# A change to a kernel

A Trainium2 kernel in raw Bass. Each change is traced through the code before it is run; then its result is given, and at the end why.

## The inputs

From the reference program:

~~~python
kernel_name = 'mk_flamingo_gated_d2_seqx_r4_f7f0a2'
~~~

The reference program's inputs, by name, type and shape:

~~~text
x: float32 [8, 256, 256]
ctx_1024: float32 [8, 120, 256]
mask_Bx1x1xS2_ff0: float32 [8, 1, 1, 120]
g_xattn: float32 [2]
g_ffn: float32 [2]
L0_xattn_Wq: float32 [256, 256]
L0_xattn_bq: float32 [256]
L0_xattn_Wk: float32 [256, 256]
L0_xattn_bk: float32 [256]
L0_xattn_Wv: float32 [256, 256]
L0_xattn_bv: float32 [256]
L0_xattn_Wo: float32 [256, 256]
L0_xattn_bo: float32 [256]
L0_ffn_router_w: float32 [256, 8]
L0_ffn_w_gate: float32 [8, 256, 688]
L0_ffn_w_up: float32 [8, 256, 688]
L0_ffn_w_down: float32 [8, 688, 256]
L1_xattn_Wq: float32 [256, 256]
L1_xattn_bq: float32 [256]
L1_xattn_Wk: float32 [256, 256]
L1_xattn_bk: float32 [256]
L1_xattn_Wv: float32 [256, 256]
L1_xattn_bv: float32 [256]
L1_xattn_Wo: float32 [256, 256]
L1_xattn_bo: float32 [256]
L1_ffn_router_w: float32 [8, 256]
L1_ffn_w1_all: float32 [8, 256, 256]
L1_ffn_w2_all: float32 [8, 256, 256]
~~~

## The kernel

This version passes the check below. Parts that the changes do not touch are left out, as marked.

~~~python
from contextlib import ExitStack
import concourse.bass as bass
from concourse import mybir
F32 = mybir.dt.float32
BF16 = mybir.dt.bfloat16
I32 = mybir.dt.int32
U32 = mybir.dt.uint32
ALU = mybir.AluOpType
ACT = mybir.ActivationFunctionType
X = mybir.AxisListType.X
P = 128
NEG = -1000000000.0
def need(eng, sem, value):
    if not isinstance(value, int) or value > 0:
        eng.wait_ge(sem, value)
def apart(eng, passed, *waits):
    for sem, v in waits:
        need(eng, sem, v)
    if any(not isinstance(v, int) for _, v in waits):
        eng.sem_inc(passed, 1)
def flamingo_kernel(nc, x, ctx_rows, mask, g_xattn, g_ffn, attn_w, attn_b, router_w, experts, out):
    NB, S, D = x.shape
    K = ctx_rows.shape[1]
    H = 16
    DH = D // H
    HP = P // DH
    KT = D // P
    NT = NB * S // P
    QT = S // P
    NU = NT
    Q4 = 32
    NE = router_w[0].shape[1]
    TOPK = 2
    HID = [experts[0][0].shape[2], experts[1][0].shape[2]]
# ... lines 35 to 46 stand in the diff
            return es.enter_context(nc.sbuf_tensor(name, shape, dt))
        def sem(name):
            return es.enter_context(nc.semaphore(name))
        x_sb = sb("x_sb", [P, NT, D])
        w_all = sb("w_all", [P, NE * EW[0]])
        w_att = sb("w_att", [P, 4, KT, D])
# ... lines 53 to 57 left out
        bv = sb("bv", [P, D])
# ... lines 59 to 64 left out
        kv_at = (NE - 1) * EW[0]
        kT_all = w_all[:, kv_at:kv_at + NB * KT * K].rearrange("p (b m k) -> p b m k", b=NB, m=KT)
        v_early = sb("v_early", [P, 2, HP, 3, DH])
        v_late = w_all[:, kv_at + NB * KT * K:kv_at + NB * KT * K + (NB - 2) * HP * 3 * DH].rearrange(
            "p (b g s d) -> p b g s d", b=NB - 2, g=HP, s=3)
        q_flat = sb("q_flat", [P, 2 * KT * 2 * S])
        qT = q_flat[:, :].rearrange("p (f m e s) -> p f m e s", f=2, m=KT, e=2)
        ctx_sb = q_flat[:, 0:NB * D].rearrange("p (b d) -> p b d", b=NB)
# ... lines 73 to 79 stand in the diff
        mT = share[:, 3328:3456]
# ... lines 81 to 93 stand in the diff
        ctx_q = sb("ctx_q", [P, 2, 2 * (P + DH)])
        recT = sb("recT", [P, 2, 2, 4])
        st1 = sb("st1", [P, 2, QT, 6])
        mv1 = sb("mv1", [P, 2, QT, 2])
        ve1 = sb("ve1", [P, 2, QT])
        rstd1 = sb("rstd1", [P, 2, QT])
        nm1 = sb("nm1", [P, 2, QT])
        st2 = sb("st2", [P, QT, 6])
        mv2 = sb("mv2", [P, QT, 2])
# ... lines 103 to 110 stand in the diff
        rk = share[:, 3888:3904].rearrange("p (t e) -> p t e", t=2)
        prod = share[:, 3904:3936].rearrange("p (t k e) -> p t k e", t=2, k=TOPK)
        idxf = share[:, 3936:3940].rearrange("p (t k) -> p t k", t=2)
        top8 = sb("top8", [P, NT, 8])
# ... lines 115 to 132 stand in the diff
        hmask = sb("hmask", [P, HP])
        emask = sb("emask", [P, 2])
# ... lines 135 to 139 left out
        eR = sb("eR", [P, NE])
        thr = sb("thr", [P, NT])
        jrow = sb("jrow", [P, MAX_BLOCKS])
        lower = sb("lower", [P, NE, NE])
        mhalf = sb("mhalf", [P, QT])
        ps = es.enter_context(nc.psum_tensor("ps", [P, 8, 512], F32))
# ... lines 146 to 153 left out
        L_b1 = sem("layer1_value_biases_loaded")
        L_ctx = [sem(f"ctx_loaded{h}") for h in range(2)]
# ... lines 156 to 164 stand in the diff
        C_mf = sem("mask_rows_zeroed")
        C_v = sem("consts_vector")
# ... lines 167 to 176 left out
        p_pv = [sem(f"ctx_psum_half{h}") for h in range(2)]
# ... lines 178 to 190 left out
        d_r1, d_mask, d_rk, d_slot, d_cum = (sem(n) for n in ("route_step", "mask_ready", "rank_read", "slots_ready", "cum_ready"))
        d_r2 = sem("route2_step")
        d_f = sem("final_route_step")
# ... lines 194 to 199 left out
        f_exp = sem("top_exp_ready")
        b_x, b_up, b_h, b_hT, b_y = (sem(n) for n in ("blkT_psum", "up_psum", "h_used", "hT_psum", "y_psum"))
# ... lines 202 to 208 stand in the diff
        def value_rows(b):
            return v_early[0:K, b, :, :, :] if b < 2 else v_late[0:K, b - 2, :, :, :]
# ... lines 211 to 213 left out
        def run_blocks(eng, l, step):
            for j in range(U3 + 1):
                step(j, j % U3, (j - 1) // U3, j == 0, False)
            with eng.Fori(1, (MAX_BLOCKS - U3) // U3) as i:
                for u in range(U3):
                    step(U3 * i + (1 + u), (1 + u) % U3, i, False, False)
            for j in (MAX_BLOCKS - 2, MAX_BLOCKS - 1):
# ... lines 221 to 241 left out
        def _(sp):
# ... lines 243 to 258 left out
            sp.dma_start(bv[:, :], v_b.unsqueeze(0).to_broadcast([P, D])).then_inc(L_vr, 16)
            sp.dma_start(x_sb[:, 2:4, :], xv[:, 2:4, :]).then_inc(L_x[1], 16)
            load_ctx(1)
            load_wo(0)
            sp.dma_start(bo[:, :], o_b.unsqueeze(0).to_broadcast([P, D])).then_inc(L_gates, 16)
            sp.dma_start(wr[:, 0, :, :], router_w[0].rearrange("(k p) n -> p k n", p=P)).then_inc(L_vr, 16)
            for i, (a, z) in enumerate(((4, 8), (8, 16))):
                sp.dma_start(x_sb[:, a:z, :], xv[:, a:z, :]).then_inc(L_x[i + 2], 16)
            q_b, k_b, v_b, o_b = attn_b[1]
            sp.dma_start(bq[:, 1, :], q_b).then_inc(L_small1, 16)
            sp.dma_start(bk[:, 1, :], k_b).then_inc(L_small1, 16)
            sp.dma_start(wr[:, 1, :, :], router_w[1].rearrange("(k p) n -> p k n", p=P)).then_inc(L_small1, 16)
            for l in range(2):
                for e in range(NE):
                    sp.wait_ge(p_o, NU * l + min(1 + 2 * e, NU - 2))
                    if l == 0 and e == NE - 2:
                        sp.wait_ge(p_k, 4)
                        sp.wait_ge(p_v, NB)
# ... lines 277 to 301 stand in the diff
                    load_att(1, 1, L_wk)
                    load_att(1, 0, L_wq)
                    load_att(1, 2, L_wv)
# ... lines 305 to 316 stand in the diff
                sp.dma_start(ov[:, b, :, :], x_sb[:, 2 * b:2 * b + 2, :]).then_inc(D_out[b % 2], 16)
            sp.wait_ge(D_out[0], 16 * NB // 2)
            sp.wait_ge(D_out[1], 16 * NB // 2)
        @block.gpsimd
        def _(g):
            g.memset(ident[:], 0.0).then_inc(C_id, 1)
            g.memset(hmask[:], 1.0).then_inc(C_g, 1)
            g.memset(mhalf[:], -0.5).then_inc(C_g, 1)
            g.memset(sel[:], 0.0).then_inc(C_g, 1)
            g.wait_ge(C_id, 1)
            g.affine_select(out=ident[:], in_=ident[:], compare_op=ALU.not_equal, fill=1.0, base=0,
                            pattern=[[-1, P]], channel_multiplier=1).then_inc(C_id, 1)
            g.wait_ge(C_g, 3)
            g.affine_select(out=hmask[:], in_=hmask[:], compare_op=ALU.is_ge, fill=0.0, base=0,
                            pattern=[[-DH, HP]], channel_multiplier=1).then_inc(C_g, 1)
            g.affine_select(out=sel[:], in_=sel[:], compare_op=ALU.not_equal, fill=-1.0, base=0,
                            pattern=[[-1, 4], [0, K]], channel_multiplier=1).then_inc(C_g, 1)
            g.wait_ge(C_g, 5)
            g.affine_select(out=hmask[:], in_=hmask[:], compare_op=ALU.is_ge, fill=0.0, base=DH - 1,
                            pattern=[[DH, HP]], channel_multiplier=-1).then_inc(C_g, 1)
            for n in range(1, 4):
                g.affine_select(out=sel[:], in_=sel[:], compare_op=ALU.not_equal, fill=-1.0, base=-Q4 * n,
                                pattern=[[-1, 4], [0, K]], channel_multiplier=1).then_inc(C_g, 1)
                g.wait_ge(C_g, 6 + n)
            g.memset(ones[:], 1.0).then_inc(C_g, 1)
            g.memset(m4[:], 0.0).then_inc(C_g, 1)
            g.memset(v_early[:, :, :, 1, :], 1.0).then_inc(C_g, 1)
            g.memset(v_late[:, :, :, 1, :], 1.0).then_inc(C_g, 1)
            def ramp(t, n, step, base, per):
                return g.iota(t, pattern=[[step, n]], base=base, channel_multiplier=per,
                              allow_small_or_imprecise_dtypes=True)
            def late_consts():
                g.memset(tri[:], 1.0).then_inc(C_g, 1)
                g.memset(lower[:], 1.0).then_inc(C_g, 1)
                g.wait_ge(C_g, 15)
                g.affine_select(out=tri[:], in_=tri[:], compare_op=ALU.is_ge, fill=0.0, base=-1,
                                pattern=[[1, P]], channel_multiplier=-1).then_inc(C_g, 1)
                g.affine_select(out=lower[:], in_=lower[:], compare_op=ALU.is_ge, fill=0.0, base=-1,
                                pattern=[[1, NE], [-1, NE]], channel_multiplier=0).then_inc(C_g, 1)
                ramp(iota8[:], NE, 1, 0, 0).then_inc(C_g, 1)
# ... lines 357 to 362 stand in the diff
                g.wait_ge(s_ve, 2 * v_)
                g.tensor_tensor(out_, ve, ready, ALU.pow).then_inc(s_pw, 1)
                g.wait_ge(s_pw, v_)
                g.tensor_tensor(nm, nm, out_, ALU.mult).then_inc(s_out, 1)
            def ln1_rstd(B):
                f = B % 2
                g.wait_ge(d_mv1, 2 * B + 2)
                need(g, a_xn1, B - 1)
                rstd((mv1[:, f, :, 0], mv1[:, f, :, 1]), ve1[:, f, :], rstd1[:, f, :], nm1[:, f, :], mhalf[:],
                     g_ve1, g_pw1, B + 1, g_rs1)
            def ln2_rstd(G):
                qt = G % 2
                g.wait_ge(d_mv2, G + 1)
# ... lines 376 to 403 stand in the diff
                ln1_rstd(NB * l + 1)
                if l == 0:
                    late_consts()
                for u in range(NU):
                    b, even, nxt = at(u)
                    B, G = NB * l + b, NU * l + u
# ... lines 410 to 431 stand in the diff
            a.dma_start(bk[:, 0, :], k_b).then_inc(L_qk, 16)
            a.dma_start(bq[:, 0, :], q_b).then_inc(L_qk, 16)
            a.dma_start(gates[:, 0:2], g_xattn.unsqueeze(0).to_broadcast([P, 2])).then_inc(L_gates, 16)
            a.dma_start(gates[:, 2:4], g_ffn.unsqueeze(0).to_broadcast([P, 2])).then_inc(L_gates, 16)
            a.wait_ge(C_mf, 1)
            for g in range(4):
                a.dma_start(mask_f[Q4 * g:Q4 * g + 3, :, :], mask.unsqueeze(0).to_broadcast([3, NB, K])).then_inc(L_mask, 16)
            a.dma_start(mask_col[0:K, :], mask.rearrange("b k -> k b"), allow_slow_non_contiguous=True).then_inc(L_mcol, 16)
            for l in range(2):
# ... lines 441 to 445 left out
                def k_evac(h, m):
                    a.wait_ge(p_k, 4 * l + 2 * h + m + 1)
                    a.activation(kT_all[:, 4 * h:4 * h + 4, m, :], ps[:, BANK_K[l][h][m], 0:4 * K].rearrange("p (b n) -> p b n", b=4),
                                 ACT.Identity, bias=bk[:, l, m:m + 1]).then_inc(a_k, 1)
# ... lines 450 to 461 left out
                def q_evac(B, banks):
                    need(a, p_e, 2 * B - 2)
                    a.wait_ge(C_q, l + 1)
                    for m in range(KT):
                        a.wait_ge(p_q, 2 * B + m + 1)
                        for e in range(2):
                            i = a.activation(qT[:, B % 2, m, e, :], ps[:, banks[m], 0:S], ACT.Identity,
                                             bias=bq4[:, l, m, e:e + 1], scale=qs[:, e:e + 1])
# ... lines 470 to 474 left out
                def exp(G, h):
                    a.wait_ge(p_e, G + 1)
                    need(a, p_pv[h], G)
                    src = ps[0:K, 4 + 2 * h:6 + 2 * h, :]
                    dst = probs[0:K, h, :, :, :].rearrange("p g j q -> p g (j q)")
                    b = G % NU // 2
                    if l == 0:
                        a.activation(dst, src, ACT.Exp, bias=mask_col[0:K, b:b + 1]).then_inc(a_e[h], 1)
                    else:
                        a.activation(dst, src, ACT.Exp).then_inc(a_e[h], 1)
                def ln2_apply(G):
# ... lines 486 to 493 stand in the diff
                    need(a, p_lg, G)
                    a.copy(xn2T[:, :, :], ps[:, 6, 0:KT * P].rearrange("p (k n) -> p k n", k=KT)).then_inc(a_x2, 1)
                B0, G0 = NB * l, NU * l
# ... lines 497 to 540 left out
                    if u >= 1:
                        ln2_apply(G - 1)
# ... lines 543 to 549 stand in the diff
                    nq = len(UP[l]) // 2 or 1
                    if l == 0:
                        for q in range(2):
                            a.wait_ge(b_up, 4 * j + 2 * q + 1)
                            need(a, e_h, 2 * j - 1 + q)
                            a.activation(act_sb[:, 344 * q:344 * q + 344], ps[:, 2 * q, 0:344], ACT.Silu).then_inc(e_act, 1)
                    else:
                        a.wait_ge(b_up, 4 * MAX_BLOCKS + j + 1)
                        a.wait_ge(e_h, 2 * MAX_BLOCKS + j)
                        a.activation(act_sb[:, 0:HID[1]], ps[:, 0, 0:HID[1]], ACT.Relu).then_inc(e_act, 1)
                    a.wait_ge(b_hT, 2 * j + 1 if l == 0 else 2 * MAX_BLOCKS + j + 1)
                    need(a, b_y, J)
                    n = min(4, KD[l])
                    a.copy(hT[:, 0:n, :], ps[:, 4, 0:n * P].rearrange("p (c n) -> p c n", c=n)).then_inc(e_hT, 1)
                run_blocks(a, l, blk)
        @block.vector
        def _(v):
# ... lines 567 to 580 left out
            def split_mask():
                v.wait_ge(L_mask, 64)
                v.wait_ge(C_e, 3)
                v.tensor_scalar(mask_f, mask_f, mk[:, 0:1], -NEG, ALU.mult, ALU.mult).then_inc(d_m, 1)
                v.wait_ge(d_m, 1)
                for part in range(1, 3):
                    v.tensor_copy(mask_hi, mask_f).then_inc(d_m, 1)
                    v.wait_ge(d_m, 2 * part)
                    v.scalar_tensor_tensor(out=mask_f, in0=mask_hi, scalar=mk[:, 1:2] if part == 1 else sel[:, 2, 0:1], in1=mask_f,
                                           op0=ALU.mult, op1=ALU.add).then_inc(d_m, 1)
                    v.wait_ge(d_m, 2 * part + 1)
                v.tensor_copy(mask3[:, :, :], mask_f).then_inc(d_m, 1)
            def split_bias(l):
                v.tensor_scalar(bo[:, :], bo[:, :], mk[:, 0:1], -0.25, ALU.mult, ALU.mult).then_inc(d_bo, 1)
                v.wait_ge(d_bo, 5 * l + 1)
                for part in range(1, 3):
                    v.tensor_copy(bo_rows[:, :], bo[:, :]).then_inc(d_bo, 1)
                    v.wait_ge(d_bo, 5 * l + 2 * part)
                    v.scalar_tensor_tensor(out=bo[:, :], in0=bo_rows[:, :], scalar=mk[:, 1:2] if part == 1 else sel[:, 2, 0:1],
                                           in1=bo[:, :], op0=ALU.mult, op1=ALU.add).then_inc(d_bo, 1)
# ... lines 601 to 607 stand in the diff
                        v.wait_ge(L_x[min(B, 3)], 16)
                    need(v, a_xn1, B - 1)
                    for t in range(2):
                        v.bn_stats(st1[:, f, t, :], x_sb[:, 2 * b + t, :]).then_inc(d_st1, 1)
                    for t in range(2):
# ... lines 613 to 619 stand in the diff
                                v.wait_ge(d_c1, 2 * (NB * L + b) + t + 1)
                            xt = x_sb[:, 2 * b + t, :]
                            v.scalar_tensor_tensor(out=xt, in0=yg[:, b, t, k, :], scalar=wcomb[:, 2 * b + t, k:k + 1],
                                                   in1=xt, op0=ALU.mult, op1=ALU.add).then_inc(d_comb if k else d_c1, 1)
                def values(B, bank):
# ... lines 625 to 627 left out
                    v.tensor_tensor(value_rows(b)[:, :, 0:3:2, :], ps[0:K, bank, 0:D].rearrange("p (g s d) -> p g s d", s=2, d=DH),
                                    bv[0:K, :].rearrange("p (g s d) -> p g s d", s=2, d=DH), ALU.add).then_inc(d_v, 1)
# ... lines 630 to 635 left out
                def divide(G):
                    for h in range(2):
                        v.wait_ge(p_pv[h], G + 1)
# ... lines 639 to 652 left out
                def residual(G):
                    qt = G % 2
                    v.wait_ge(p_o, G + 1)
                    xt = x_sb[:, G % NU, :]
                    v.scalar_tensor_tensor(out=xt, in0=ps[:, 1, 0:D], scalar=tg[:, l:l + 1], in1=xt,
                                           op0=ALU.mult, op1=ALU.add).then_inc(d_o, 1)
                    v.wait_ge(d_o, G + 1)
                    v.bn_stats(st2[:, qt, :], xt).then_inc(d_st2, 1)
                    v.wait_ge(d_st2, G + 1)
                    need(v, a_xn2, G - 1)
                    v.bn_aggr(mv2[:, qt, :], st2[:, qt, :]).then_inc(d_mv2, 1)
                def logits_copy(G, bank):
                    v.wait_ge(p_lg, G + 1)
                    need(v, d_mask, G // 2)
                    v.tensor_copy(logits[:, G % 2, :], ps[:, bank, 2 * P:2 * P + NE]).then_inc(d_lg, 1)
                def route1(B):
# ... lines 669 to 672 left out
                    for t in range(2):
                        v.wait_ge(d_r1, 7 * B + t + 1)
                        v.max_index(idx8[:, t, :], topnow[:, t, :], logits[:, t, :]).then_inc(d_r1, 1)
# ... lines 676 to 681 stand in the diff
                                    idxf[:, :, :].unsqueeze(3).to_broadcast([P, 2, TOPK, NE]), ALU.is_equal).then_inc(d_r1, 1)
                    v.wait_ge(d_r1, 7 * B + 7)
                    need(v, p_rk, B)
                    need(v, d_cum, 2 * B)
                    v.tensor_tensor(maskb[:, :, :], oh[:, :, 0, :], oh[:, :, 1, :], ALU.add).then_inc(d_mask, 1)
                def route2(B):
                    b = B % NB
                    v.wait_ge(p_rk, B + 1)
                    v.tensor_tensor(rk[:, :, :], ps[:, 3, 0:2 * NE].rearrange("p (t e) -> p t e", t=2),
                                    eR[:, :].unsqueeze(1).to_broadcast([P, 2, NE]), ALU.add).then_inc(d_rk, 1)
                    v.wait_ge(d_rk, B + 1)
                    v.tensor_tensor(prod[:, :, :, :], onehot[:, 2 * b:2 * b + 2, :, :],
# ... lines 694 to 705 stand in the diff
                    first_consts()
                    query_bias(0)
                    split_mask()
                    v.wait_ge(L_mcol, 16)
                    v.tensor_scalar(mask_col[0:K, :], mask_col[0:K, :], NEG, None, ALU.mult).then_inc(C_v, 2)
# ... lines 711 to 762 left out
                bc = lambda t, n: t.unsqueeze(1).to_broadcast([P, n, NE])
# ... lines 764 to 767 left out
                v.wait_ge(d_f, F + 1)
                v.tensor_tensor(pad_i[:, :], cnt[:, :], eR[:, :], ALU.add).then_inc(d_f, 1)
                c16 = cmpb[:, 0:NE * NT].rearrange("p (e t) -> p e t", e=NE)
                v.tensor_tensor(c16, cnt[:, :].unsqueeze(2).to_broadcast([P, NE, NT]),
                                thr[:, :].unsqueeze(1).to_broadcast([P, NE, NT]), ALU.is_gt).then_inc(d_f, 1)
                v.wait_ge(d_f, F + 3)
                v.tensor_reduce(nb[:, :], c16, X, ALU.add).then_inc(d_f, 1)
                v.wait_ge(d_f, F + 4)
# ... lines 776 to 794 stand in the diff
                v.tensor_tensor(jc[:, :], jc[:, :], sbx[:, :], ALU.subtract).then_inc(d_f, 1)
                v.wait_ge(d_f, F + 13)
                v.tensor_scalar(jc[:, :], jc[:, :], float(P), -float(REGION), ALU.mult, ALU.add).then_inc(d_f, 1)
# ... lines 798 to 824 stand in the diff
                            v.wait_ge(b_up, 4 * j + 2 * q + 2)
                            need(v, b_hT, 2 * j)
                            v.tensor_tensor(h_sb[:, 344 * q:344 * q + 344], act_sb[:, 344 * q:344 * q + 344],
                                            ps[:, 2 * q + 1, 0:344], ALU.mult).then_inc(e_h, 1)
                    else:
                        v.wait_ge(e_act, 2 * MAX_BLOCKS + j + 1)
# ... lines 831 to 839 stand in the diff
                        v.tensor_copy(hT[:, 4, :], ps[:, 5, 0:P])
# ... lines 841 to 854 stand in the diff
                v.tensor_reduce(zsum[:, :], top8[:, :, :], X, ALU.add).then_inc(C_v, 1)
                v.tensor_tensor(wcomb[:, :, 0], top8[:, :, 0], top8[:, :, 1], ALU.add).then_inc(C_v, 1)
                v.wait_ge(C_v, 2 + 6 * l + 2)
                v.scalar_tensor_tensor(out=zsum[:, :], in0=zsum[:, :], scalar=1e-6 if l == 0 else 0.0, in1=wcomb[:, :, 0],
                                       op0=ALU.mult, op1=ALU.add).then_inc(C_v, 1)
# ... lines 860 to 862 left out
                v.tensor_scalar(zsum[:, :], zsum[:, :], tg[:, 2 + l:3 + l], None, ALU.mult).then_inc(C_v, 1)
                v.wait_ge(C_v, 2 + 6 * l + 5)
                v.tensor_tensor(wcomb[:, :, :], e01, zsum[:, :].unsqueeze(2).to_broadcast([P, NT, TOPK]), ALU.mult).then_inc(C_v, 1)
# ... lines 866 to 870 left out
        def _(t):
            t.wait_ge(C_id, 2)
            for l in range(2):
# ... lines 874 to 905 left out
                def scores(G):
                    b, qt, f = G % NU // 2, G % 2, G // 2 % 2
# ... lines 908 to 920 left out
                def shifted(G):
                    b, qt, f = G % NU // 2, G % 2, G // 2 % 2
# ... lines 923 to 1093 left out
                t.wait_ge(d_rk, B1)
                ranks(B1)
# ... lines 1096 to 1102 stand in the diff
                    t.wait_ge(L_xg[u], 16 * i + (16 + 16 * (MAX_BLOCKS // U3) * l))
                    need(t, e_x, J)
                    for k in range(KT):
                        i = t.transpose(ps[:, 7, k * P:(k + 1) * P], xg[:, u, k * P:(k + 1) * P], ident[:, :])
                    i.then_inc(b_x, 1)
                def up(j, off):
                    J = MAX_BLOCKS * l + j
                    t.wait_ge(e_x, J + 1)
                    for n, (bank, col, w) in enumerate(UP[l]):
                        if l == 0:
                            need(t, e_h, 2 * j - 1 + n // 2) if n % 2 else need(t, e_act, 2 * j - 1 + n // 2)
# ... lines 1114 to 1120 stand in the diff
                    if l == 0:
                        t.wait_ge(e_h, 2 * j + 2)
                        need(t, e_hT, j)
                    else:
                        t.wait_ge(e_h, 2 * MAX_BLOCKS + j + 1)
                        t.wait_ge(e_hT, MAX_BLOCKS + j)
                    for c, at_, _ in DOWN[l]:
                        if c == 4:
                            i.then_inc(b_hT, 1)
                            need(t, e_hTv, j)
                        n = min(P, HID[l] - at_)
                        i = t.transpose(ps[0:n, 4 + c // 4, (c % 4) * P:(c % 4 + 1) * P], h_sb[:, at_:at_ + n], ident[:, :])
                    i.then_inc(b_hT, 1)
                def down(j, off):
                    J = MAX_BLOCKS * l + j
                    t.wait_ge(e_hT, J + 1)
                    if l == 0:
# ... lines 1138 to 1149 stand in the diff
                    off_before = off
                    off = weights(j)
                    if not first:
                        h_t(j - 1)
                    up(j, off)
                    if u == 1:
                        off_before = weights(j - 1)
                    if not last:
                        block_t(j + 1, (u + 1) % U3, i if u == 1 else i + 1)
# ... lines 1159 to 1164 left out
def kernel(**inputs):
# ... lines 1166 to 1170 left out
    def dram(name, a):
        a = np.ascontiguousarray(a)
        arrays[name] = a
        return nc.dram_tensor(name, a.shape, mybir.dt.from_np(a.dtype), kind="ExternalInput").ap()
    I = {k: np.asarray(v) for k, v in inputs.items()}
# ... lines 1176 to 1192 left out
~~~

## The check

Each version is built for the chip and then run in the instruction-level simulator with its race detector on. The run must end, and the outputs must be finite and agree with the reference within bounds. A version can fail by a data race, a semaphore race, a deadlock, NaN or inf, wrong values, a read of memory that it has not written, or a refusal by the build. The simulator fills memory that was never written with NaN and refuses most reads of bytes that still belong to an earlier tile.

## Change 1, to the kernel above

~~~diff
--- before.py
+++ after.py
@@ -35,12 +35,13 @@
     KD = [-(-h // P) for h in HID]
     MAX_BLOCKS = (NT * P * TOPK + NE * (P - 1)) // P
     REGION = NT * P + P
+    DX = D + 2
     UPW = [2 * HID[0], HID[1]]
     EW = [KT * UPW[l] + KD[l] * D for l in range(2)]
     U3 = 3
     assert MAX_BLOCKS % U3 == 0 and QT == 2 and KT == 2
-    xs_dram = nc.dram_tensor("xs_dram", [NE * REGION, D], F32, kind="Internal").ap()
-    ys_dram = nc.dram_tensor("ys_dram", [MAX_BLOCKS * P, D], F32, kind="Internal").ap()
+    xs_dram = nc.dram_tensor("xs_dram", [NE * REGION + P, DX], F32, kind="Internal").ap()
+    ys_dram = nc.dram_tensor("ys_dram", [(NT * TOPK + MAX_BLOCKS) * P, D], F32, kind="Internal").ap()
     es = ExitStack()
     with es:
         def sb(name, shape, dt=F32):
@@ -73,7 +74,7 @@
         ctxT = w_all[:, (NE - 2) * EW[0]:(NE - 2) * EW[0] + KT * NB * K].rearrange("p (k b n) -> p k b n", k=KT, b=NB)
         m4 = sb("m4", [P, P])
         cT = sb("cT", [P, 2, KT, P])
-        xn2 = sb("xn2", [P, 6, D])
+        xn2 = sb("xn2", [P, 6, DX])
         share = sb("share", [P, 3968])
         probs = share[:, 0:2048].rearrange("p (h g j q) -> p h g j q", h=2, g=2, j=4)
         ctx_n = share[:, 3072:3328]
@@ -81,13 +82,14 @@
         xn2T = share[:, 3456:3712].rearrange("p (k n) -> p k n", k=KT)
         xn1 = share[:, 2048:2560].rearrange("p (t d) -> p t d", t=QT)
         xn1T = share[:, 2560:3072].rearrange("p (k s) -> p k s", k=KT)
-        xg = share[:, 0:768].rearrange("p (u d) -> p u d", u=U3)
-        xgT = share[:, 768:1024].rearrange("p (k n) -> p k n", k=KT)
-        act_sb = share[:, 1024:1712]
-        h_sb = share[:, 1712:2400]
-        hT = share[:, 2400:3168].rearrange("p (c n) -> p c n", c=6)
-        y_sb = share[:, 3168:3936].rearrange("p (u d) -> p u d", u=U3)
-        zrow = y_sb[:, 1, :]
+        at_x = U3 * DX
+        xg = share[:, 0:at_x].rearrange("p (u d) -> p u d", u=U3)
+        xgT = share[:, at_x:at_x + 256].rearrange("p (k n) -> p k n", k=KT)
+        act_sb = share[:, at_x + 256:at_x + 944]
+        h_sb = share[:, at_x + 944:at_x + 1632]
+        hT = share[:, at_x + 1632:at_x + 2400].rearrange("p (c n) -> p c n", c=6)
+        y_sb = share[:, at_x + 2400:at_x + 3168].rearrange("p (u d) -> p u d", u=U3)
+        zrow = share[:, 0:DX]
         yg = w_all[:, NE * EW[1]:NE * EW[1] + NB * QT * TOPK * D].rearrange("p (b t k d) -> p b t k d", b=NB, t=QT, k=TOPK)
         mask_f = share[:, 0:NB * K].rearrange("p (b k) -> p b k", b=NB)
         mask_hi = share[:, NB * K:NB * K + NB * K // 2].bitcast(BF16).rearrange("p (b k) -> p b k", b=NB)
@@ -103,8 +105,13 @@
         ve2 = sb("ve2", [P, QT])
         rstd2 = sb("rstd2", [P, QT])
         nm2 = sb("nm2", [P, QT])
-        jc, be, sbx = (share[:, 2048 + n * MAX_BLOCKS:2048 + (n + 1) * MAX_BLOCKS] for n in range(3))
-        cmpb = share[:, 2400:2400 + MAX_BLOCKS * NE]
+        jc, sbx = (share[:, 2048 + n * MAX_BLOCKS:2048 + (n + 1) * MAX_BLOCKS] for n in range(2))
+        be = sb("be", [P, MAX_BLOCKS])
+        tokid = sb("tokid", [P, NT])
+        spare = sb("spare", [P, MAX_BLOCKS])
+        xid = sb("xid", [P, U3])
+        dest_i = sb("dest_i", [P, U3], I32)
+        cmpb = share[:, 2400:2400 + MAX_BLOCKS * (NE + 1)]
         logits = share[:, 3840:3856].rearrange("p (t e) -> p t e", t=2)
         topnow = share[:, 3856:3872].rearrange("p (t e) -> p t e", t=2)
         idx8 = share[:, 3872:3888].bitcast(U32).rearrange("p (t e) -> p t e", t=2)
@@ -115,18 +122,14 @@
         onehot = sb("onehot", [P, NT, TOPK, NE])
         maskb = sb("maskb", [P, 2, NE], BF16)
         cumb = sb("cumb", [P, NE], BF16)
-        slotf = sb("slotf", [P, NT, TOPK])
-        slot_now = sb("slot_now", [P, 2, TOPK], I32)
+        slotf = sb("slotf", [P, 2, TOPK])
+        slot_now = sb("slot_now", [P, 2, 2, TOPK], I32)
         cnt = sb("cnt", [P, NE])
         pad_i = sb("pad_i", [P, NE], I32)
         nb = sb("nb", [P, NE])
-        sbk = sb("sbk", [P, NE])
-        tot1 = sb("tot1", [P, 1])
+        sbk = sb("sbk", [P, NE + 1])
         xrow_i = sb("xrow_i", [P, MAX_BLOCKS], I32)
         woff_i = sb("woff_i", [P, MAX_BLOCKS], I32)
-        yoff = sb("yoff", [P, NE])
-        yslot = sb("yslot", [P, NT, TOPK])
-        yslot_i = sb("yslot_i", [P, NT, TOPK], I32)
         zsum = sb("zsum", [P, NT])
         wcomb = sb("wcomb", [P, NT, TOPK])
         ident = sb("ident", [P, P])
@@ -156,9 +159,9 @@
         L_exp = sem("experts_loaded")
         L_xg = [sem(f"block_loaded{u}") for u in range(U3)]
         D_y = [sem(f"block_stored{u}") for u in range(U3)]
-        D_sc = sem("tokens_scattered")
+        D_sc = [sem(f"tokens_scattered{f}") for f in range(2)]
         D_pad = sem("pads_scattered")
-        D_gl = [sem(f"results_gathered{b}") for b in range(NB)]
+        D_gl = [sem(f"results_loaded{b}") for b in range(NB)]
         D_out = [sem(f"out_stored{i}") for i in range(2)]
         C_id = sem("identity_ready")
         C_g = sem("consts_pool")
@@ -202,7 +205,11 @@
         e_x, e_act, e_hT, e_hTv, e_y, e_h = (sem(n) for n in ("blkT_ready", "act_ready", "hT_ready_a", "hT_ready_v", "y_ready", "h_ready"))
         g_z = sem("zeros_ready")
         d_bo = sem("bias_rows_step")
-        d_yi = sem("result_indices_ready")
+        g_id = sem("token_numbers_ready")
+        g_pass = sem("results_passed")
+        d_e0 = sem("first_experts_ready")
+        d_xid = sem("block_tokens_read")
+        d_dest = sem("block_rows_ready")
         block = es.enter_context(nc.Block())
         BANK_C = ((0, 1), (5, 7))
         BANK_K = (((4, 5), (7, 7)), ((4, 2), (0, 1)))
@@ -277,25 +284,26 @@
                     if l == 0 and e == NE - 1:
                         sp.wait_ge(p_pv[1], NU)
                     load_expert(sp, l, e)
-                sp.wait_ge(d_f, 2 + 22 * l)
-                sp.wait_ge(g_z, l + 1)
+                sp.wait_ge(d_f, 2 + 18 * l)
+                sp.wait_ge(g_z, 2 * l + 2)
                 for e in range(NE):
                     row = sp.value_load(pad_i[0:1, e:e + 1], min_val=0, max_val=NE * REGION - P)
                     sp.dma_start(xs_dram[bass.ds(row, P), :], zrow).then_inc(D_pad, 16)
-                sp.wait_ge(D_sc, 16 * TOPK * NT * (l + 1))
-                sp.wait_ge(D_pad, 16 * NE * (l + 1))
-                sp.wait_ge(d_f, 16 + 22 * l)
+                if l == 0:
+                    sp.dma_start(xs_dram[NE * REGION:NE * REGION + P, :], zrow).then_inc(D_pad, 16)
+                for f in range(2):
+                    sp.wait_ge(D_sc[f], 16 * TOPK * NT // 2 * (l + 1))
+                sp.wait_ge(D_pad, 16 * (NE * (l + 1) + 1))
+                sp.wait_ge(d_f, 16 + 18 * l)
                 def load_block(j, u):
                     J = MAX_BLOCKS * l + j
                     if not (isinstance(j, int) and j < U3):
                         sp.wait_ge(b_x, J - U3 + 1)
-                    row = sp.value_load(xrow_i[0:1, bass.ds(j, 1)], min_val=0, max_val=NE * REGION - P)
+                        sp.wait_ge(d_xid, J - U3 + 1)
+                    row = sp.value_load(xrow_i[0:1, bass.ds(j, 1)], min_val=0, max_val=NE * REGION)
                     sp.dma_start(xg[:, u, :], xs_dram[bass.ds(row, P), :]).then_inc(L_xg[u], 16)
-                def store_block(j, u):
-                    sp.wait_ge(e_y, MAX_BLOCKS * l + j + 1)
-                    sp.dma_start(ys_dram[bass.ds(j * P, P), :], y_sb[:, u, :]).then_inc(D_y[u], 16)
-                for j in range(2 * U3):
-                    load_block(j, j % U3)
+                for j in range(U3):
+                    load_block(j, j)
                 if l == 0:
                     load_ctx(0)
                     load_ctx(1)
@@ -305,12 +313,15 @@
                     load_wo(1)
                     sp.dma_start(bv[:, :], v_b.unsqueeze(0).to_broadcast([P, D])).then_inc(L_b1, 16)
                     sp.dma_start(bo[:, :], o_b.unsqueeze(0).to_broadcast([P, D])).then_inc(L_b1, 16)
-                with sp.Fori(2, MAX_BLOCKS // U3) as i:
+                with sp.Fori(1, MAX_BLOCKS // U3) as i:
                     for u in range(U3):
                         load_block(U3 * i + u, u)
-                        store_block(U3 * i + (u - 2 * U3), u)
-                for j in range(MAX_BLOCKS - 2 * U3, MAX_BLOCKS):
-                    store_block(j, j % U3)
+                for u in range(U3):
+                    sp.wait_ge(D_y[u], 16 * MAX_BLOCKS // U3 * (l + 1))
+                for b in range(NB):
+                    sp.dma_start(yg[:, b, :, :, :].rearrange("p t k d -> p t (k d)"),
+                                 ys_dram[b * QT * P * TOPK:(b + 1) * QT * P * TOPK, :].rearrange(
+                                     "(t p k) d -> p t (k d)", t=QT, k=TOPK)).then_inc(D_gl[b], 16)
             ov = out.rearrange("b (t p) d -> p b t d", p=P)
             for b in range(NB):
                 sp.wait_ge(d_comb, NT + 2 * (b + 1))
@@ -357,6 +368,9 @@
                 ramp(eR[:], NE, REGION, 0, 0).then_inc(C_g, 1)
                 ramp(thr[:], NT, P, 0, 0).then_inc(C_g, 1)
                 ramp(jrow[:], MAX_BLOCKS, 1, 0, 0).then_inc(C_g, 1)
+                ramp(tokid[:], NT, TOPK * P, 0, TOPK).then_inc(C_g, 1)
+                ramp(spare[:], MAX_BLOCKS, P, NT * P * TOPK, 1).then_inc(C_g, 1)
+                g.wait_ge(C_g, 23)
             def rstd(mv, ve, out_, nm, ready, s_ve, s_pw, v_, s_out):
                 g.tensor_scalar(nm, mv[0], -1.0, None, ALU.mult).then_inc(s_ve, 1)
                 g.tensor_scalar(ve, mv[1], 1e-5, None, ALU.add).then_inc(s_ve, 1)
@@ -376,28 +390,23 @@
                 need(g, a_xn2, G - 1)
                 rstd((mv2[:, qt, 0:1], mv2[:, qt, 1:2]), ve2[:, qt:qt + 1], rstd2[:, qt:qt + 1], nm2[:, qt:qt + 1],
                      mhalf[:, 0:1], g_ve2, g_pw2, G + 1, g_rs2)
-            def gather(l, b):
-                for t in range(2):
-                    for k in range(TOPK):
-                        g.indirect_dma_start(yg[:, b, t, k, :], None, ys_dram,
-                                             bass.IndirectOffsetOnAxis(ap=yslot_i[:, 2 * b + t, k:k + 1], axis=0)
-                                             ).then_inc(D_gl[b], 16)
             def scatter(B):
                 l, b = B // NB, B % NB
+                s = (NU * l + 2 * b) % 6
+                g.wait_ge(d_e0, B + 1)
+                g.tensor_copy(xn2[:, s:s + 2, D], tokid[:, 2 * b:2 * b + 2]).then_inc(g_id, 1)
+                g.wait_ge(g_id, B + 1)
                 g.wait_ge(d_slot, B + 1)
                 for t in range(2):
                     for k in range(TOPK):
-                        g.indirect_dma_start(xs_dram, bass.IndirectOffsetOnAxis(ap=slot_now[:, t, k:k + 1], axis=0),
-                                             xn2[:, (NU * l + 2 * b + t) % 6, :], None).then_inc(D_sc, 16)
+                        g.indirect_dma_start(xs_dram, bass.IndirectOffsetOnAxis(ap=slot_now[:, B % 2, t, k:k + 1], axis=0),
+                                             xn2[:, s + t, :], None).then_inc(D_sc[B % 2], 16)
+            def store_block(l, j, u):
+                J = MAX_BLOCKS * l + j
+                apart(g, g_pass, (e_y, J + 1), (d_dest, J + 1))
+                g.indirect_dma_start(ys_dram, bass.IndirectOffsetOnAxis(ap=dest_i[:, u:u + 1], axis=0),
+                                     y_sb[:, u, :], None).then_inc(D_y[u], 16)
             for l in range(2):
-                if l == 1:
-                    for u in range(U3):
-                        g.wait_ge(D_y[u], 16 * MAX_BLOCKS // U3)
-                    g.wait_ge(d_yi, 1)
-                    gather(0, 0)
-                    gather(0, 1)
-                    gather(0, 2)
-                g.memset(zrow, 0.0).then_inc(g_z, 1)
                 if l == 1:
                     g.memset(v_late[:, :, :, 1, :], 1.0).then_inc(C_vz, 1)
                 ln1_rstd(NB * l)
@@ -410,22 +419,24 @@
                     if even:
                         if b >= 3:
                             scatter(B - 3)
-                    else:
-                        if b + 2 < NB:
-                            ln1_rstd(B + 2)
-                        if l == 1 and b + 3 < NB:
-                            gather(0, b + 3)
+                    elif b + 2 < NB:
+                        ln1_rstd(B + 2)
                     if u > 0:
                         ln2_rstd(G - 1)
                 scatter(NB * l + NB - 3)
                 ln2_rstd(NU * l + NU - 1)
+                for h in range(2):
+                    g.wait_ge(p_pv[h], NU * (l + 1))
+                g.memset(zrow, 0.0).then_inc(g_z, 1)
+                g.wait_ge(g_z, 2 * l + 1)
+                g.memset(zrow[:, D:D + 1], 1000000.0).then_inc(g_z, 1)
                 scatter(NB * l + NB - 2)
                 scatter(NB * l + NB - 1)
-            for u in range(U3):
-                g.wait_ge(D_y[u], 2 * 16 * MAX_BLOCKS // U3)
-            g.wait_ge(d_yi, 2)
-            for b in range(NB):
-                gather(1, b)
+                for j in range(U3):
+                    store_block(l, j, j)
+                with g.Fori(1, MAX_BLOCKS // U3) as i:
+                    for u in range(U3):
+                        store_block(l, U3 * i + u, u)
         @block.scalar
         def _(a):
             q_b, k_b, v_b, o_b = attn_b[0]
@@ -486,8 +497,9 @@
                     qt = G % 2
                     a.wait_ge(g_rs2, G + 1)
                     need(a, p_x2, G - 5)
-                    need(a, D_sc, 64 * (G // 2 - 2))
-                    a.activation(xn2[:, G % 6, :], x_sb[:, G % NU, :], ACT.Identity, bias=nm2[:, qt:qt + 1],
+                    if G // 2 >= 3:
+                        a.wait_ge(D_sc[(G // 2 - 3) % 2], 64 * ((G // 2 - 3) // 2 + 1))
+                    a.activation(xn2[:, G % 6, 0:D], x_sb[:, G % NU, :], ACT.Identity, bias=nm2[:, qt:qt + 1],
                                  scale=rstd2[:, qt:qt + 1]).then_inc(a_xn2, 1)
                 def x2_evac(G):
                     a.wait_ge(p_x2, G + 1)
@@ -543,7 +555,7 @@
                 x2_evac(G0 + NU - 2)
                 ln2_apply(G0 + NU - 1)
                 x2_evac(G0 + NU - 1)
-                a.wait_ge(d_f, 17 + 22 * l)
+                a.wait_ge(d_f, 17 + 18 * l)
                 a.activation(top8[:, :, :], top8[:, :, :], ACT.Exp).then_inc(f_exp, 1)
                 def blk(j, u, i, first, last):
                     J = MAX_BLOCKS * l + j
@@ -601,7 +613,7 @@
                     v.wait_ge(d_bo, 5 * l + 2 * part + 1)
                 v.tensor_copy(bo_rows[:, :], bo[:, :]).then_inc(C_bo, 1)
             for l in range(2):
-                F = 22 * l
+                F = 18 * l
                 def ln1_stats(B):
                     b, f = B % NB, B % 2
                     if B < 3 or B == 4:
@@ -613,7 +625,7 @@
                         v.wait_ge(d_st1, 2 * B + t + 1)
                         v.bn_aggr(mv1[:, f, t, :], st1[:, f, t, :]).then_inc(d_mv1, 1)
                 def combine(L, b):
-                    v.wait_ge(D_gl[b], 64 * (L + 1))
+                    v.wait_ge(D_gl[b], 16 * (L + 1))
                     for k in range(TOPK):
                         for t in range(2):
                             if k:
@@ -676,6 +688,8 @@
                     v.tensor_copy(top8[:, 2 * b:2 * b + 2, :], topnow[:, :, :]).then_inc(d_r1, 1)
                     v.wait_ge(d_r1, 7 * B + 5)
                     v.tensor_copy(idxf[:, :, :], idx8[:, :, 0:TOPK]).then_inc(d_r1, 1)
+                    s = (NU * l + 2 * b) % 6
+                    v.tensor_scalar(xn2[:, s:s + 2, D + 1], idx8[:, :, 0], 1.0, None, ALU.add).then_inc(d_e0, 1)
                     v.wait_ge(d_r1, 7 * B + 6)
                     oh = onehot[:, 2 * b:2 * b + 2, :, :]
                     v.tensor_tensor(oh, iota8[:, :].unsqueeze(1).unsqueeze(1).to_broadcast([P, 2, TOPK, NE]),
@@ -694,12 +708,12 @@
                                     rk[:, :, :].unsqueeze(2).to_broadcast([P, 2, TOPK, NE]), ALU.mult).then_inc(d_r2, 1)
                     v.tensor_tensor(cumb[:, :], cumb[:, :], maskb[:, 0, :], ALU.add).then_inc(d_cum, 1)
                     v.wait_ge(d_r2, 2 * B + 1)
-                    v.tensor_reduce(slotf[:, 2 * b:2 * b + 2, :], prod[:, :, :, :], X, ALU.add).then_inc(d_r2, 1)
+                    v.tensor_reduce(slotf[:, :, :], prod[:, :, :, :], X, ALU.add).then_inc(d_r2, 1)
                     v.wait_ge(d_cum, 2 * B + 1)
                     v.tensor_tensor(cumb[:, :], cumb[:, :], maskb[:, 1, :], ALU.add).then_inc(d_cum, 1)
                     v.wait_ge(d_r2, 2 * B + 2)
-                    need(v, D_sc, 64 * B)
-                    v.tensor_copy(slot_now[:, :, :], slotf[:, 2 * b:2 * b + 2, :]).then_inc(d_slot, 1)
+                    need(v, D_sc[B % 2], 64 * (B // 2))
+                    v.tensor_copy(slot_now[:, B % 2, :, :], slotf[:, :, :]).then_inc(d_slot, 1)
                 B0, G0 = NB * l, NU * l
                 if l == 0:
                     ln1_stats(B0)
@@ -776,19 +790,19 @@
                 c8 = cmpb[:, 0:NE * NE].rearrange("p (e f) -> p e f", e=NE)
                 v.tensor_tensor(c8, lower[:, :, :], bc(nb[:, :], NE), ALU.mult).then_inc(d_f, 1)
                 v.wait_ge(d_f, F + 5)
-                v.tensor_reduce(sbk[:, :], c8, X, ALU.add).then_inc(d_f, 1)
+                v.tensor_reduce(sbk[:, 0:NE], c8, X, ALU.add).then_inc(d_f, 1)
                 v.wait_ge(d_f, F + 6)
-                v.tensor_scalar(tot1[:, :], nb[:, NE - 1:NE], sbk[:, NE - 1:NE], -1.0, ALU.add, ALU.add).then_inc(d_f, 1)
+                v.tensor_tensor(sbk[:, NE:NE + 1], nb[:, NE - 1:NE], sbk[:, NE - 1:NE], ALU.add).then_inc(d_f, 1)
                 v.wait_ge(d_f, F + 7)
-                v.tensor_scalar(jc[:, :], jrow[:, :], tot1[:, 0:1], None, ALU.min).then_inc(d_f, 1)
+                v.tensor_scalar(jc[:, :], jrow[:, :], sbk[:, NE:NE + 1], None, ALU.min).then_inc(d_f, 1)
                 v.wait_ge(d_f, F + 8)
-                cj = cmpb[:, :].rearrange("p (j e) -> p j e", e=NE)
-                v.tensor_tensor(cj, jc[:, :].unsqueeze(2).to_broadcast([P, MAX_BLOCKS, NE]),
-                                bc(sbk[:, :], MAX_BLOCKS), ALU.is_ge).then_inc(d_f, 1)
+                cj = cmpb[:, :].rearrange("p (j e) -> p j e", e=NE + 1)
+                v.tensor_tensor(cj, jc[:, :].unsqueeze(2).to_broadcast([P, MAX_BLOCKS, NE + 1]),
+                                sbk[:, :].unsqueeze(1).to_broadcast([P, MAX_BLOCKS, NE + 1]), ALU.is_ge).then_inc(d_f, 1)
                 v.wait_ge(d_f, F + 9)
                 v.tensor_reduce(be[:, :], cj, X, ALU.add).then_inc(d_f, 1)
                 v.wait_ge(d_f, F + 10)
-                v.tensor_tensor(cj, cj, bc(sbk[:, :], MAX_BLOCKS), ALU.mult).then_inc(d_f, 1)
+                v.tensor_tensor(cj, cj, sbk[:, :].unsqueeze(1).to_broadcast([P, MAX_BLOCKS, NE + 1]), ALU.mult).then_inc(d_f, 1)
                 v.wait_ge(d_f, F + 11)
                 v.tensor_reduce(sbx[:, :], cj, X, ALU.max).then_inc(d_f, 1)
                 v.wait_ge(d_f, F + 12)
@@ -798,27 +812,15 @@
                 v.wait_ge(d_f, F + 14)
                 v.scalar_tensor_tensor(out=xrow_i[:, :], in0=be[:, :], scalar=float(REGION), in1=jc[:, :],
                                        op0=ALU.mult, op1=ALU.add).then_inc(d_f, 1)
-                v.tensor_scalar(woff_i[:, :], be[:, :], float(EW[l]), -float(EW[l]), ALU.mult, ALU.add).then_inc(d_f, 1)
+                v.tensor_scalar(woff_i[:, :], be[:, :], float(NE), float(EW[l]), ALU.min, ALU.mult).then_inc(d_f, 1)
                 v.wait_ge(d_tm, l + 1)
                 v.tensor_tensor(top8[:, :, :], top8[:, :, :], zsum[:, :].unsqueeze(2).to_broadcast([P, NT, 8]),
                                 ALU.subtract).then_inc(d_f, 1)
-                v.scalar_tensor_tensor(out=yoff[:, :], in0=sbk[:, :], scalar=float(P), in1=eR[:, :],
-                                       op0=ALU.mult, op1=ALU.subtract).then_inc(d_f, 1)
-                v.wait_ge(d_f, F + 18)
-                c32 = cmpb[:, 0:NT * TOPK * NE].rearrange("p (n e) -> p n e", e=NE)
-                v.tensor_tensor(c32, onehot[:, :, :, :].rearrange("p t k e -> p (t k) e"), bc(yoff[:, :], NT * TOPK),
-                                ALU.mult).then_inc(d_f, 1)
-                v.wait_ge(d_f, F + 19)
-                v.tensor_reduce(yslot[:, :, :].rearrange("p t k -> p (t k)"), c32, X, ALU.add).then_inc(d_f, 1)
-                v.wait_ge(d_f, F + 20)
-                v.tensor_tensor(yslot[:, :, :], yslot[:, :, :], slotf[:, :, :], ALU.add).then_inc(d_f, 1)
                 v.memset(cumb[:], 0.0).then_inc(d_f, 1)
-                v.wait_ge(d_f, F + 21)
-                v.tensor_copy(yslot_i[:, :, :], yslot[:, :, :]).then_inc(d_yi, 1)
                 def blk(j, u, i, first, last):
                     J = MAX_BLOCKS * l + j
                     if first:
-                        x_evac(J, j)
+                        x_evac(J, j, u)
                     if l == 0:
                         for q in range(2):
                             v.wait_ge(e_act, 2 * j + q + 1)
@@ -831,9 +833,9 @@
                         v.wait_ge(b_hT, 2 * MAX_BLOCKS + j)
                         v.tensor_tensor(h_sb[:, 0:HID[1]], act_sb[:, 0:HID[1]], act_sb[:, 0:HID[1]], ALU.mult).then_inc(e_h, 1)
                     if not last:
-                        x_evac(J + 1, j + 1)
+                        x_evac(J + 1, j + 1, (u + 1) % U3)
                     if not first:
-                        y_evac(J - 1, (u - 1) % U3, i)
+                        y_evac(J - 1, j - 1, (u - 1) % U3, i)
                     if l == 0:
                         v.wait_ge(b_hT, 2 * j + 2)
                         need(v, b_y, j)
@@ -841,14 +843,19 @@
                         r = REST
                         v.tensor_copy(hT[0:r, 5, :], ps[0:r, 5, P:2 * P]).then_inc(e_hTv, 1)
                     if last:
-                        y_evac(J, u, i)
-                def x_evac(J, j):
+                        y_evac(J, j, u, i)
+                def x_evac(J, j, u):
                     v.wait_ge(b_x, J + 1)
+                    need(v, d_dest, J - U3 + 1)
+                    v.scalar_tensor_tensor(out=xid[:, u:u + 1], in0=xg[:, u, D + 1:D + 2], scalar=be[:, bass.ds(j, 1)],
+                                           in1=xg[:, u, D:D + 1], op0=ALU.not_equal, op1=ALU.add).then_inc(d_xid, 1)
                     need(v, b_up, 4 * j if l == 0 else 4 * MAX_BLOCKS + j)
                     v.tensor_copy(xgT[:, :, :], ps[:, 7, 0:KT * P].rearrange("p (k n) -> p k n", k=KT)).then_inc(e_x, 1)
-                def y_evac(J, u, i):
+                def y_evac(J, j, u, i):
+                    v.wait_ge(d_xid, J + 1)
+                    need(v, D_y[u], 16 * i + 16 * (MAX_BLOCKS // U3) * l)
+                    v.tensor_tensor(dest_i[:, u:u + 1], xid[:, u:u + 1], spare[:, bass.ds(j, 1)], ALU.min).then_inc(d_dest, 1)
                     v.wait_ge(b_y, J + 1)
-                    need(v, D_y[u], 16 * i + 16 * (MAX_BLOCKS // U3) * l)
                     v.tensor_copy(y_sb[:, u, :], ps[:, 6, 0:D]).then_inc(e_y, 1)
                 v.wait_ge(f_exp, l + 1)
                 e01 = top8[:, :, 0:TOPK]
@@ -1096,7 +1103,7 @@
                 t.wait_ge(d_cum, 2 * NB * (l + 1))
                 t.wait_ge(d_rk, NB * (l + 1))
                 t.matmul(ps[:, 7, 0:NE], ones[:, :], cumb[:, :], start=True, stop=True).then_inc(f_cnt, 1)
-                t.wait_ge(d_f, 16 + 22 * l)
+                t.wait_ge(d_f, 16 + 18 * l)
                 t.wait_ge(L_exp, 16 * (4 * NE if l == 0 else 4 * NE + 2 * NE))
                 def block_t(j, u, i):
                     J = MAX_BLOCKS * l + j
@@ -1114,7 +1121,7 @@
                         else:
                             t.wait_ge(e_act, 2 * MAX_BLOCKS + j)
                         for k in range(KT):
-                            i = t.matmul(ps[:, bank, 0:w], xgT[:, k, :], w_all[:, bass.ds(off + (k * UPW[l] + col), w)],
+                            i = t.matmul(ps[:, bank, 0:w], xgT[:, k, :], w_all[:, bass.ds(off + (k * UPW[l] + col - EW[l]), w)],
                                          start=(k == 0), stop=(k == KT - 1))
                         i.then_inc(b_up, 1)
                 def h_t(j):
@@ -1138,12 +1145,12 @@
                         t.wait_ge(e_hTv, j + 1)
                     need(t, e_y, J)
                     for c, _, r in DOWN[l]:
-                        i = t.matmul(ps[:, 6, 0:D], hT[0:r, c, :], w_all[0:r, bass.ds(off + (KT * UPW[l] + c * D), D)],
+                        i = t.matmul(ps[:, 6, 0:D], hT[0:r, c, :], w_all[0:r, bass.ds(off + (KT * UPW[l] + c * D - EW[l]), D)],
                                      start=(c == 0), stop=(c == KD[l] - 1))
                     i.then_inc(b_y, 1)
                 block_t(0, 0, 0)
                 def weights(j):
-                    return t.value_load(woff_i[0:1, bass.ds(j, 1)], min_val=0, max_val=(NE - 1) * EW[l])
+                    return t.value_load(woff_i[0:1, bass.ds(j, 1)], min_val=EW[l], max_val=NE * EW[l])
                 off, off_before = None, None
                 def blk(j, u, i, first, last):
                     nonlocal off, off_before
~~~

### Trace

1. The diff, in order.
- `DX = D + 2`; `xs_dram` gains two columns and P rows, and `ys_dram` becomes token-ordered rows plus spare rows.
- `xn2` widens to DX. `xg`, `xgT`, `act_sb`, `h_sb`, `hT` and `y_sb` shift inside `share`; `zrow` becomes `share[:, 0:DX]`.
- `be` leaves `share`; `tokid`, `spare`, `xid` and `dest_i` are new; `cmpb` widens to NE + 1.
- `slotf` shrinks, `slot_now` is doubled, `sbk` gains a column, and the yslot buffers go.
- `D_sc` splits by parity; `g_id`, `g_pass`, `d_e0`, `d_xid`, `d_dest` are new.
- SP: pads, block loads, result loads. GpSimd: scatter, zero row, block stores. ScalarE: the `D_sc` wait. VectorE: expert column, block tables, `x_evac`, `y_evac`. TensorE: offsets minus `EW[l]`.

2. Sizes. D=256, NB=8, NT=16 and NE=8 agree with the slices. `MAX_BLOCKS` = (4096+1016)//128 = 39, a multiple of 3; REGION = 2176. HID[0] is 688, so EW[0] = 4288. With at_x = 774, `xg` is 0:774, `xgT` 774:1030, `act_sb` 1030:1718, `h_sb` 1718:2406, `hT` 2406:3174, `y_sb` 3174:3942, inside 3968. `cmpb` ends at 2400+351 = 2751. SBUF growth is roughly 100 bytes net after the removals; the total cannot be formed.

3. Does the shared memory collide? `zrow` lies over `probs`. GpSimd waits `p_pv[h]` at `NU * (l + 1)` for both halves before the memset, so the last reads of `probs` are over. The second memset waits `g_z` 2l+1, and SP waits 2l+2. Block load 0 overwrites `zrow`, but SP first waits `D_pad` at 16*(8(l+1)+1): 9 DMAs in layer 0 and 17 in all by layer 1, which match. `y_sb` now reaches `idxf` at 3936; layer 1 writes that only after `combine`, which follows `D_gl` and so every `D_y`.

4. Token columns. Could VectorE or GpSimd overwrite columns D and D+1 of an `xn2` slot while an older scatter reads it? For B=3 the slot is that of B=0. ScalarE waits `D_sc[0]` >= 64 before writing G=6; the logits of G=6 derive from it, and `route1(3)` follows those logits. GpSimd's copy follows `d_e0` >= 4. Both writes are therefore behind the scatter's full completion.

5. Parity counts. Could scatter 2's increments satisfy the wait meant for scatter 0? Scatter 2 needs `d_slot` 3, and `route2(2)` first executes `need(v, D_sc[B % 2], 64 * (B // 2))`, that is 64. B=15 asks 64*7 on `D_sc[1]`, the seven earlier odd scatters. No two scatters of one parity are in flight together, the condition under which the Trainium skill's DMA page warns that partial counts mislead. SP's final 256(l+1) per parity equals four scatters of 64 per layer.

6. `slotf` is now reused each B. The earlier copy and the later reduce are both on VectorE, whose queue is strict FIFO per the Trainium skill's TensorE page; several self-waits on later VectorE instructions lie between. `slot_now[:, B % 2]` is guarded by the same `D_sc` wait as step 5.

7. Tables. `sbk[8]` becomes the total at d_f F+7, which `jc` waits for. For a live block, `be` counts starts <= jc, giving expert+1. For an unused block, jc = total, `be` = 9, `sbx` = total, and the row is 9*2176-2176 = 17408 = NE*REGION, whose P rows were filled with `zrow`. The load maximum and the extra P rows fit. `woff_i` is min(be,8)*EW; TensorE subtracts EW, so the offset runs from 0 to 7*EW.
The increments of d_f: woff 16, top8 17, memset 18; F = 18*l and the printed 16 and 17 waits agree.

8. Destinations. `tokid[p,t]` = 256t+2p. `xid` adds (e0+1 != be): 0 for the first expert, 1 for the second. A pad gives 1000001, and the min takes `spare` = 4096+128j+p, at most 9087 of 9088 rows. Real rows stop at 4095 and all rows are distinct, as the DMA page demands of a scatter. The result load's `(t p k) d` with b*512 reads exactly row 256t+2p+k. Every such row is written, since each token goes to two experts.

9. `spare` and `tokid` first reads. C_g goes 21, 22, 23 in `late_consts`, and GpSimd waits 23 there. Its later `g_rs1`/`g_rs2` increments reach VectorE through ScalarE well before the blocks.

10. Block slots. For j=0 `x_evac` fills xid[0]; no `d_dest` wait. At j=1, `x_evac(2)` and `y_evac(0)` run. Middle, i=5, u=0, j=16: `x_evac(17)` asks `d_dest` >= 15, which `y_evac(14)` gave in the previous block; `y_evac(15)` uses slot 0 and asks `D_y[0]` >= 80, the five stores of blocks 0 to 12. Last: block 38 in slot 2 asks 192, the twelve stores 2 to 35. The `D_y` wait now precedes both the `dest_i` and `y_sb` writes. `dest_i` waits `d_xid` J+1 for its own `xid`.
SP's load of J waits `b_x` and `d_xid` J-2, covering both readers of the old `xg`.

11. Deadlock? GpSimd stores after its last scatters; those need routing only. VectorE waits for stores three blocks back, and GpSimd waits for `e_y` and `d_dest` of that older block. SP preloads three blocks rather than six, and TensorE asks only for the next. No cycle.

12. The removed GpSimd `D_y` waits used to protect the layer-1 memset of `v_late`, which lies in expert 7's weights. The last `store_block(0, 38, 2)` waits `e_y` 39, which follows `b_y` 39, hence all layer-0 matmuls. The `yg` loads wait all `D_y`, so the layer-0 weights under them, taken here to be those of experts 3 to 5, are no longer read. `combine` waits 16*(L+1), one DMA per layer.

13. Legality. `indirect_dma_start` stays on GpSimd, with SBUF and DRAM operands. The int32 outputs follow the existing conversions. `be[:, bass.ds(j, 1)]` is a register-addressed pointer scalar on VectorE inside the loop; the Trainium skill does not say that this form is barred. It remains the least supported point, together with the indirect store within `Fori`.

14. Weighing: all counts, rows and overlays close. The riskiest new access is the indirect store of `y_sb` through `dest_i`, closed by `apart(g, g_pass, (e_y, J + 1), (d_dest, J + 1))` and by the `D_y` wait in `y_evac`. The forecast is a pass, with a remainder for a build refusal over the register-addressed scalar.

Verdict before the run: it passes the check (chance of passing: 77 in 100).

### Result

The version passed the check. It also gave the right result on a Trainium2 chip.

## Why change 1 passed

A near version failed with a data race:

~~~text
RaceCondition: Single-core race (core 0)
WRITE(xid) without proper synchronization with prior op READ(xid) which is DVE instruction #394, but this WRITE is only synchronized with DVE instructions through #393.
Prior Instruction I-3295 : DVE TensorScalarPtr wait:S[block_tokens_read]>=1 out=[dt.int32@dest_i_set:[[3, 128], [1, 1]]] in=[dt.float32@xid_set+1:[[6, 128], [1, 1]], dt.float32@be_set:[[39, 128], [1, 1]], dt.float32@xid_set:[[6, 128], [1, 1]]] op0=AluOpType.not_equal reverse0=False op1=AluOpType.add reverse1=False apply_transpose=False is_tensor_scalar_addr=False is_scalar_tensor_tensor=True is_tensor_tensor_scan=False negate_second_output=False  update:S[block_rows_ready]++1
[cut]
~~~

From that version to this one (the hunks that bear on the fault; 10 others are left out):

~~~diff
--- before.py
+++ after.py
@@ -108,8 +108,9 @@
         jc, sbx = (share[:, 2048 + n * MAX_BLOCKS:2048 + (n + 1) * MAX_BLOCKS] for n in range(2))
         be = sb("be", [P, MAX_BLOCKS])
-        tokid = sb("tokid", [P, NT + 1])
-        xid = sb("xid", [P, U3, 2])
+        tokid = sb("tokid", [P, NT])
+        spare = sb("spare", [P, MAX_BLOCKS])
+        xid = sb("xid", [P, U3])
         dest_i = sb("dest_i", [P, U3], I32)
-        cmpb = share[:, 2400:2400 + MAX_BLOCKS * NE]
+        cmpb = share[:, 2400:2400 + MAX_BLOCKS * (NE + 1)]
         logits = share[:, 3840:3856].rearrange("p (t e) -> p t e", t=2)
         topnow = share[:, 3856:3872].rearrange("p (t e) -> p t e", t=2)
@@ -844,5 +847,7 @@
                 def x_evac(J, j, u):
                     v.wait_ge(b_x, J + 1)
-                    v.tensor_copy(xid[:, u, :], xg[:, u, D:D + 2]).then_inc(d_xid, 1)
+                    need(v, d_dest, J - U3 + 1)
+                    v.scalar_tensor_tensor(out=xid[:, u:u + 1], in0=xg[:, u, D + 1:D + 2], scalar=be[:, bass.ds(j, 1)],
+                                           in1=xg[:, u, D:D + 1], op0=ALU.not_equal, op1=ALU.add).then_inc(d_xid, 1)
                     need(v, b_up, 4 * j if l == 0 else 4 * MAX_BLOCKS + j)
                     v.tensor_copy(xgT[:, :, :], ps[:, 7, 0:KT * P].rearrange("p (k n) -> p k n", k=KT)).then_inc(e_x, 1)
@@ -850,6 +855,5 @@
                     v.wait_ge(d_xid, J + 1)
                     need(v, D_y[u], 16 * i + 16 * (MAX_BLOCKS // U3) * l)
-                    v.scalar_tensor_tensor(out=dest_i[:, u:u + 1], in0=xid[:, u, 1:2], scalar=be[:, bass.ds(j, 1)], in1=xid[:, u, 0:1],
-                                           op0=ALU.not_equal, op1=ALU.add).then_inc(d_dest, 1)
+                    v.tensor_tensor(dest_i[:, u:u + 1], xid[:, u:u + 1], spare[:, bass.ds(j, 1)], ALU.min).then_inc(d_dest, 1)
                     v.wait_ge(b_y, J + 1)
                     v.tensor_copy(y_sb[:, u, :], ps[:, 6, 0:D]).then_inc(e_y, 1)
~~~

The most fragile place is `xid`: three columns, each reused every U3 = 3 blocks and touched only by VectorE instructions. `x_evac` writes column u for block J, and `y_evac` reads it to form `dest_i` after block J's `d_xid` count. The next write of that column, for block J + 3, must follow that read. `need(v, d_dest, J - U3 + 1)` secures this, because `y_evac` increments `d_dest` on the reading instruction itself.

The near version has no such wait in `x_evac`. Its message names the read: the TensorScalarPtr with `wait:S[block_tokens_read]>=1`, which reads `xid_set` and updates `block_rows_ready`, so it is block 0's `dest_i`. The unnamed writer is likely the `tensor_copy` into `xid` for block 3. It was ordered behind DVE work only through #393, while the read is #394.

The rule comes from the message: for the race detector a VectorE write needs a wait or an explicit drain behind an earlier VectorE read of the same bytes even on one queue. The Trainium skill agrees in kind: it says that VectorE's DRAIN is not a data-visibility fence. It measures stale data for read-after-write, not for this write-after-read. The comparison with `be` also moved from `y_evac` into `x_evac`; the reader of `xid` is now the `ALU.min`, under the same semaphore. The near version was not run on the chip.

The trace in hindsight. The forecast was right. Step 10 decided it: "x_evac(17) asks `d_dest` >= 15", which `y_evac(14)` supplies, is exactly the wait whose lack raced. It did not single out `xid` as the risk, and step 14 named `y_sb` through `dest_i` instead.

Step 2 is false in "roughly 100 bytes net": the listed SBUF tensors grow 448, then change by -112, +16, +4 and -4, and lose 288, giving 64 bytes per partition before any padding. The other numbers recount, except step 12's "experts 3 to 5".

Step 12's "experts 3 to 5" is wrong: with HID[1] = 256, EW[1] is 1024 and `yg` lies over columns 8192 to 16384 of `w_all`, in the layer-0 weights of experts 1 to 3; step 3's order of `combine` before layer 1's `idxf` write rests on left-out lines. The result settles step 13's doubt over the register-addressed scalar and the indirect store in `Fori`.

To carry over. When a small rotating buffer is written and read by the same engine in a pipelined loop, find the wait by which each reuse follows the previous slot's last read; program order on VectorE did not satisfy the race detector here.
